# A change to a kernel

A Trainium2 kernel in raw Bass. Each change is traced through the code before it is run; then its result is given, and at the end why.

## The inputs

From the reference program:

~~~python
kernel_name = 'mk_adaln_d1_jaxref_r4_1663d6'
~~~

The reference program's inputs, by name, type and shape:

~~~text
L0_attn_hidden_states: float32 [2, 2048, 512]
L0_attn_in_proj_w: float32 [2048, 512]
L0_attn_conv_w: float32 [1024, 1, 4]
L0_attn_conv_b: float32 [1024]
L0_attn_x_proj_w: float32 [160, 1024]
L0_attn_dt_proj_w: float32 [1024, 128]
L0_attn_dt_proj_b: float32 [1024]
L0_attn_A_log: float32 [1024, 16]
L0_attn_D: float32 [1024]
L0_attn_out_proj_w: float32 [512, 1024]
L0_ffn_factors: float32 [8, 512, 512]
L0_ffn_bias: float32 [512]
L0_c: float32 [2, 512]
L0_wmod: float32 [512, 3072]
~~~

## The kernel

This version passes the check below. Parts that the changes do not touch are left out, as marked.

~~~python
from contextlib import ExitStack
import itertools
import math
import concourse.bass as bass
from concourse import mybir
F32 = mybir.dt.float32
ALU = mybir.AluOpType
ACT = mybir.ActivationFunctionType
P = 128
BATCH, SEQ, DIM = 2, 2048, 512
E, N, TAPS, RANK_DT = 1024, 16, 4, 128
RANK = 8
EPS = 1e-5
ROWS = 256
LB = ROWS // P
CHUNKS = BATCH * SEQ // ROWS
KD = DIM // P
KE = E // P
PAIRS = KE // 2
UNITS = N * PAIRS
STEPS = UNITS // 2
BANKS = 3
QUAD = 4
QUADS = UNITS // QUAD
UB_RING = 3
# ... lines 26 to 29 left out
DT_PAIRS = 5
# ... lines 31 to 33 left out
POOLED = FIRST_POOL + ON_POOL * (CHUNKS - 2) + LAST_POOL
# ... lines 35 to 38 left out
SA, CA, SB, CB = range(4)
STAGED = [0, 1, 2, 5, 3, 4]
# ... lines 41 to 43 left out
def wait(eng, sem, value):
    if value > 0:
        eng.wait_ge(sem, value)
# ... lines 47 to 51 left out
    quad, i = quad_of(unit)
# ... lines 53 to 69 left out
    for unit in ALL_UNITS:
# ... lines 71 to 80 left out
FIRST_SLOT = slot_table()
# ... lines 82 to 84 left out
    before = quad - 1
# ... lines 86 to 88 left out
def build(nc, x, win_m, xp_t, dt_t, wo_t, chan, cond_t, wmod, factors, bias, out):
# ... lines 90 to 96 left out
    bc_dram = nc.dram_tensor("bc_scratch", (2, 2, N * ROWS), F32).ap()
    with ExitStack() as ctx:
        def sb(name, shape):
            return ctx.enter_context(nc.sbuf_tensor(name, shape, F32))
        def bank(name):
            return ctx.enter_context(nc.psum_tensor(name, [P, 512], F32))
        def sem(name):
            return ctx.enter_context(nc.semaphore(name))
# ... lines 105 to 110 left out
        ga = sb("ga", [P, BATCH, DIM])
        gb = sb("gb", [P, BATCH, DIM])
        ident = sb("ident", [P, P])
# ... lines 114 to 119 left out
        cond_h = sb("cond_h", [P, KD, BATCH])
# ... lines 121 to 130 left out
        hc = sb("hc", [P, KE, ROWS])
        dtr = tanh_s[:, 0:ROWS]
        bc_s = tanh_s[0:2 * N, ROWS:2 * ROWS]
# ... lines 134 to 138 left out
        b_all = sb("b_all", [P, N, ROWS])
        c_all = sb("c_all", [P, N, ROWS])
        ub = sb("ub", [P, UB_RING, QUAD, 2, ROWS])
# ... lines 142 to 144 left out
        carry = [sb(f"carry{i}", [P, N, KE]) for i in range(BATCH)]
        seam = [sb(f"seam{i}", [P, N, PAIRS]) for i in range(2)]
        y_rows = sb("y_rows", [P, LB, E])
        xc = sb("xc", [P, LB, DIM])
        yg = sb("yg", [P, KE, ROWS])
        z2 = pre_z[:, 0:LB * DIM].rearrange("p (t d) -> p t d", t=LB)
        h2T = xa[:, :, :].rearrange("p t d -> p (t d)").rearrange("p (k r) -> p k r", k=KD)
# ... lines 152 to 158 stand in the diff
        decay = [bank(f"decay{i}") for i in range(BANKS)]
        y_bank = bank("y_bank")
        bank_a = [bank(f"bank_a{i}") for i in range(2)]
        bank_c = [bank(f"bank_c{i}") for i in range(2)]
        ub_made, decay_made, scanned = sem("ub_made"), sem("decay_made"), sem("scanned")
        turned_d, turned_p = sem("turned_d"), sem("turned_p")
        multiplied, pooled, carried = sem("multiplied"), sem("pooled"), sem("carried")
        skip_turned, y_copied = sem("skip_turned"), sem("y_copied")
        ub_product, seam_decay, seam_made, seam_zeroed = sem("ub_product"), sem("seam_decay"), sem("seam_made"), sem("seam_zeroed")
        a_full = [sem(f"a_full{i}") for i in range(2)]
        a_free = [sem(f"a_free{i}") for i in range(2)]
        c_full = [sem(f"c_full{i}") for i in range(2)]
        c_free = [sem(f"c_free{i}") for i in range(2)]
        xa_loaded, bn_a, stats_a, norm_a, z_a = sem("xa_loaded"), sem("bn_a"), sem("stats_a"), sem("norm_a"), sem("z_a")
        pre_made, tap_done, tanh_h_made, skip_made = sem("pre_made"), sem("tap_done"), sem("tanh_h_made"), sem("skip_made")
        pair_read = sem("pair_read")
        dt_made, u_made = sem("dt_made"), sem("u_made")
        h_loaded = [sem(f"h_loaded{i}") for i in range(H_TILES)]
        z_loaded = [sem(f"z_loaded{i}") for i in range(Z_TILES)]
        h_used, z_used = sem("h_used"), sem("z_used")
        bc_stored, h_copied = sem("bc_stored"), sem("h_copied")
        b_loaded = [sem(f"b_loaded{i}") for i in range(2)]
        c_loaded = [sem(f"c_loaded{i}") for i in range(2)]
        fac_added = sem("fac_added")
        xc_loaded, bn_c, stats_c, norm_c, z_c = sem("xc_loaded"), sem("bn_c"), sem("stats_c"), sem("norm_c"), sem("z_c")
        tanh_g_made, o_scaled, f_scaled, out_stored = sem("tanh_g_made"), sem("o_scaled"), sem("f_scaled"), sem("out_stored")
        small_loaded, xp_loaded, late_loaded = sem("small_loaded"), sem("xp_loaded"), sem("late_loaded")
        stage_loaded = [sem(f"stage_loaded{i}") for i in range(2)]
# ... lines 187 to 193 stand in the diff
        a_jobs, a_frees, c_jobs = A_JOBS[0] * CHUNKS, A_FREES * CHUNKS, C_JOBS * (CHUNKS - 1)
        block = ctx.enter_context(nc.Block())
        def h_lane(c, q):
            return bank_c[q % 2] if c == 0 and q >= 2 else bank_a[q % 2]
        def rounds(one_round):
            for c in range(CHUNKS):
                one_round(c, c % 2, (c + 1) // 2 if c + 1 < CHUNKS else None, (c - 1) // 2 if c else None)
        @block.sync
        def _(sp):
            def load_stage(j):
                if j >= 2:
                    sp.wait_ge(stage_used[j % 2], j // 2)
                sp.dma_start(staged[j % 2], wmod_v[STAGED[j]]).then_inc(stage_loaded[j % 2], 16)
            def store_bc(c, par):
                sp.wait_ge(a_free[1], A_FREES * c + 4)
                sp.dma_start(bc_dram[par].rearrange("i (n r) -> (i n) r", n=N), bc_s[:, :]).then_inc(bc_stored, 16)
            def load_b(c, par, h):
                if c:
                    sp.wait_ge(ub_made, QUADS * c - 2 * (1 - h))
                sp.wait_ge(bc_stored, 16 * c + 16)
                n0 = h * N // 2
                src = bc_dram[par, 0:1, n0 * ROWS:(n0 + N // 2) * ROWS].to_broadcast([P, N * ROWS // 2])
                sp.dma_start(b_all[:, n0:n0 + N // 2, :].rearrange("p n r -> p (n r)"), src).then_inc(b_loaded[h], 16)
            def load_c(c, par, h):
                if c:
                    sp.wait_ge(multiplied, products_after(UNITS * c - (1 if h else N // 2 + 1)))
                    sp.wait_ge(pooled, QUADS * c - 2 * (1 - h))
                sp.wait_ge(bc_stored, 16 * c + 16)
                n0 = h * N // 2
                src = bc_dram[par, 1:2, n0 * ROWS:(n0 + N // 2) * ROWS].to_broadcast([P, N * ROWS // 2])
                sp.dma_start(c_all[:, n0:n0 + N // 2, :].rearrange("p n r -> p (n r)"), src).then_inc(c_loaded[h], 16)
# ... lines 225 to 249 left out
            load_stage(0)
            load_stage(1)
# ... lines 252 to 256 left out
            sp.wait_ge(a_full[0], 1)
            sp.dma_start(xa[:, :, :], x_rows[1, 0]).then_inc(xa_loaded, 16)
            for m in range(H_TILES, KE):
# ... lines 260 to 280 stand in the diff
            def one_round(c, par, la, lc):
                if c:
                    load_z(c - 1, 7)
                    load_c(c, par, 1)
                if c >= 2:
                    store_out(c - 2, par, (c - 2) // 2)
# ... lines 287 to 298 stand in the diff
                    for m in range(H_TILES):
                        load_h(c + 2, m)
                    store_bc(c + 1, 1 - par)
                    load_b(c + 1, 1 - par, 0)
                for m in (3, 4):
                    load_z(c, m)
                if la is not None:
                    if c + 2 < CHUNKS:
                        load_xa(c + 2)
                    load_b(c + 1, 1 - par, 1)
                    load_c(c + 1, 1 - par, 0)
                for m in (5, 6):
                    load_z(c, m)
            def store_out(c, par, lc):
                for t in range(LB):
                    sp.wait_ge(c_free[t], C_JOBS * (c + 1))
                sp.dma_start(out_rows[par, lc], xc[:, :, :]).then_inc(out_stored, 16)
# ... lines 316 to 319 left out
            sp.dma_start(xc[:, :, :], x_rows[1, CHUNKS // 2 - 1]).then_inc(xc_loaded, 16)
# ... lines 321 to 326 left out
        def _(pool):
# ... lines 328 to 340 left out
            def deviations(c, mv, nrm, done, normed, used):
                pool.wait_ge(done, c + 1)
                wait(pool, used, c)
                pool.tensor_tensor(nrm[:, 0, :], mv[:, :, 1], small[:, 1, :], ALU.add).then_inc(normed, 1)
# ... lines 345 to 349 left out
                deviations(c, mv_c, nrm_c, stats_c, norm_c, z_c)
            def make_u(c, q):
                pair, k = PAIRS * c + q, slice(2 * q, 2 * q + 2)
# ... lines 353 to 359 stand in the diff
                pool.tensor_tensor(seam[par][:, :, :], seam[par][:, :, :], odd, ALU.mult).then_inc(seam_made, 1)
            def make_ub(quad):
                c, g = quad // QUADS, quad % QUADS
# ... lines 363 to 400 stand in the diff
                k, slot = POOLED[quad], FIRST_SLOT[quad]
                part = state_p[:, slot:slot + k, :, :]
                pool.tensor_tensor(part, part, c_all[:, n + QUAD - k:n + QUAD, :].unsqueeze(2).to_broadcast([P, k, 2, ROWS]),
                                   ALU.mult).then_inc(pooled, 1)
            def add_factor(r):
                pool.wait_ge(late_loaded, 48)
# ... lines 407 to 414 stand in the diff
                for g in range(QUADS):
                    quad = QUADS * c + g
                    if la is not None and g == 0:
                        norm_before(c + 1)
                    if lc is not None and g == 9:
                        norm_after(c - 1)
                    if quad + UB_RING - 1 < QUADS * CHUNKS:
                        make_ub(quad + UB_RING - 1)
                    multiply_c(quad)
                    if g in (0, 2, 3):
                        make_u(c, max(g, 1))
                    if c == 0 and 3 <= g < 3 + RANK - 1:
                        add_factor(g - 2)
                    if la is not None and g == 12:
                        make_u(c + 1, 0)
            rounds(one_round)
            for t in range(LB):
# ... lines 432 to 434 left out
                pool.tensor_tensor(nrm_c[:, 0, t:t + 1], mv_c[:, t, 1:2], small[:, 1, 0:1], ALU.add).then_inc(norm_l, 1)
# ... lines 436 to 438 left out
        def _(act):
            def keep_carry(unit):
                quad, i = quad_of(unit)
                pair, n = parts(unit)
                q, kept, k = pair % PAIRS, carry[pair // PAIRS % 2], POOLED[quad]
                if on_dve(unit):
                    act.wait_ge(multiplied, products_after(unit))
                    src = decay[bank_of[unit]][:, :].rearrange("p (j r) -> p j r", j=2)[:, :, ROWS - 1]
                    dst = kept[:, n, 2 * q:2 * q + 2]
                else:
# ... lines 449 to 451 left out
                    src = state_p[:, FIRST_SLOT[quad]:FIRST_SLOT[quad] + k, :, ROWS - 1]
                    dst = kept[:, n + 1 - k:n + 1, 2 * q:2 * q + 2]
                act.activation(dst, src, ACT.Copy).then_inc(carried, 1)
            def decays(unit):
                pair, n = parts(unit)
# ... lines 457 to 489 left out
            def copy_h(c, par, q):
                i, bk = q % 2, h_lane(c, q)
                h = bk[:, :].rearrange("p (j r) -> p j r", j=2)
                pair = slice(2 * q, 2 * q + 2)
# ... lines 494 to 516 left out
            def skip(c, q):
                pair = PAIRS * c + q
                act.wait_ge(a_free[q % 2], A_FREES * c + 2 + q // 2)
                wait(act, skip_turned, pair - 1)
                for j in range(2):
                    e = 2 * q + j
                    last = act.activation(skipped[:, q % 2, j, :], hc[:, e, :], ACT.Identity, scale=ch[:, e, SKIP:SKIP + 1])
                last.then_inc(skip_made, 1)
            def copy_y(pair):
                c, q = pair // PAIRS, pair % PAIRS
                act.wait_ge(turned_p, N // QUAD * (pair + 1))
                if pair == 0:
                    act.wait_ge(stage_used[0], len(STAGED) // 2)
# ... lines 530 to 533 left out
            def copy_dt(c):
                act.wait_ge(a_full[0], A_JOBS[0] * c + 4)
                act.activation(dtr[:, :], bank_a[0][:, 0:ROWS], ACT.Copy).then_inc(a_free[0], 1)
            def copy_bc(c):
                act.wait_ge(a_full[1], A_JOBS[1] * c + 4)
                wait(act, bc_stored, 16 * c)
                act.activation(bc_s[:, :], bank_a[1][0:2 * N, 0:ROWS], ACT.Copy).then_inc(a_free[1], 1)
            def soft_dt(c, q):
                pair = PAIRS * c + q
                act.wait_ge(a_full[q % 2], A_JOBS[q % 2] * c + 5 + q // 2)
                wait(act, u_made, pair - DT_PAIRS + 1)
                wait(act, decay_made, N * (pair - DT_PAIRS + 1))
                for j in range(2):
                    e, src = 2 * q + j, bank_a[q % 2][:, j * ROWS:(j + 1) * ROWS]
                    last = act.activation(dt[:, pair % DT_PAIRS, j, :], src, ACT.Softplus, bias=ch[:, e, DT_B:DT_B + 1])
                last.then_inc(dt_made, 1)
            def seam_decays(c, par):
                act.wait_ge(dt_made, PAIRS * c + PAIRS)
                wait(act, ub_made, QUADS * (c - 1))
                for q in range(PAIRS):
                    e, slot = 2 * q + 1, (PAIRS * c + q) % DT_PAIRS
                    last = act.activation(seam[par][:, :, q], decay_rate[:, e, :], ACT.Exp, scale=dt[:, slot, 1, 0:1])
                last.then_inc(seam_decay, 1)
            def tanh_gate(c, q):
                act.wait_ge(c_full[q % 2], C_JOBS * c + q // 2 + 1)
                if q == 0:
                    act.wait_ge(bc_stored, 16 * (c + 2))
# ... lines 561 to 564 left out
                act.activation(tanh_s[:, :], bank_c[q % 2][:, :], ACT.Tanh, scale=0.5).then_inc(tanh_g_made, 1)
            def tanh_gate_last(q):
                act.wait_ge(a_full[q % 2], a_jobs + q // 2 + 1)
                if q == 0:
                    act.wait_ge(bc_stored, 16 * CHUNKS)
                    act.wait_ge(a_full[1], a_jobs)
                    act.wait_ge(c_free[1], C_JOBS * (FINAL - 1) + 2)
                else:
                    act.wait_ge(a_free[(q - 1) % 2], a_frees + (q - 1) // 2 + 1)
                act.activation(tanh_s[:, :], bank_a[q % 2][:, :], ACT.Tanh, scale=0.5).then_inc(tanh_g_made, 1)
            def z_after(c):
                if c + 2 < CHUNKS:
                    act.wait_ge(tap_done, 6 * PAIRS * (c + 3))
                normalize(c, nrm_c, xc, z2, norm_c, z_c)
            def modulate_after(c, par, j):
                act.wait_ge(c_full[j], C_JOBS * c + 6)
                if j == 0 and c < CHUNKS - 2:
# ... lines 582 to 593 stand in the diff
            z_before(0)
            act.wait_ge(mods_made, 2)
# ... lines 596 to 599 left out
            copy_h(0, 0, 0)
            for q in range(1, PAIRS):
# ... lines 602 to 613 stand in the diff
                    pair = 2 * step // N
                    decays(2 * step)
                    if 2 * s % N == 4 and pair:
                        copy_y(pair - 1)
                    if la is not None:
                        if s == 5:
                            if c == 0:
                                act.wait_ge(stage_used[1], 2)
# ... lines 622 to 626 left out
                        if s in (23, 27):
                            soft_dt(c + 1, 2 * (s // 27))
# ... lines 629 to 639 stand in the diff
                        if s == 3:
                            z_before(c + 1)
# ... lines 642 to 647 left out
                        if s in (19, 29):
                            skip(c + 1, s // 29)
                        if s == 28:
                            seam_decays(c + 1, 1 - par)
                    if lc is not None:
# ... lines 653 to 656 left out
                        if s == 21:
                            act.wait_ge(mods_made, 4)
# ... lines 659 to 671 left out
            for t in range(LB):
                act.wait_ge(a_full[t], a_jobs + 5)
                for k in range(KD):
                    made = act.activation(h2T[:, k, t * P:(t + 1) * P], bank_a[t][:, k * P:(k + 1) * P], ACT.Identity,
                                          bias=mods[:, SB, k, last_par:last_par + 1],
                                          scale=mods[:, CB, k, last_par:last_par + 1])
                made.then_inc(h2_made, 1)
        @block.tensor
        def _(pe):
            def turn_skip(pair):
                pe.wait_ge(skip_made, pair + 1)
                wait(pe, y_copied, pair)
                for j in range(2):
                    for t in range(LB):
                        at = (2 * t + j) * P
# ... lines 687 to 689 left out
            def turn_state(tile, last_of_pair):
                for j in range(2):
                    for t in range(LB):
                        at = (2 * t + j) * P
# ... lines 694 to 707 left out
            def turn_states(step):
                quad = step // 2
                first = quad % (N // QUAD) == 0
# ... lines 711 to 765 left out
            def expand_dt(c, q):
                pe.wait_ge(a_free[q % 2], A_FREES * c + 4)
                if q >= 2:
                    pe.wait_ge(dt_made, PAIRS * c + q - 1)
                for j in range(2):
                    m = 2 * q + j
                    last = pe.matmul(bank_a[q % 2][:, j * ROWS:(j + 1) * ROWS], dtw[:, m * P:(m + 1) * P], dtr[:, :],
                                     start=True, stop=True)
                last.then_inc(a_full[q % 2], 1)
# ... lines 775 to 830 left out
            def turn_sums_last(q):
                pe.wait_ge(y_copied, PAIRS * FINAL + q + 1)
                pe.wait_ge(a_free[q % 2], a_frees + 2 + q // 2)
                for j in range(2):
                    for t in range(LB):
                        m = 2 * q + j
                        made = pe.transpose(bank_a[q % 2][:, j * ROWS + t * P:j * ROWS + (t + 1) * P],
                                            y_rows[:, t, m * P:(m + 1) * P], ident[:, :])
                made.then_inc(a_full[q % 2], 1)
            def project_out_last(t, q):
                if q == 0:
                    pe.wait_ge(c_free[t], c_jobs)
                pe.wait_ge(a_free[q % 2], a_frees + 3 + q // 2)
                for k in (2 * q, 2 * q + 1):
                    made = pe.matmul(bank_c[t][:, :], yg[:, k, t * P:(t + 1) * P], wo[:, k, :],
                                     start=(k == 0), stop=(k == KE - 1))
                made.then_inc(c_full[t] if q == PAIRS - 1 else sums_out, 1)
            def turn_z_last(t):
                pe.wait_ge(z_l, t + 1)
                pe.wait_ge(a_free[t], a_frees + 4)
# ... lines 851 to 896 stand in the diff
                project_h(0, 0, q, 0)
                project_h(0, 0, q, 1)
# ... lines 899 to 901 left out
            project_b_c(0, 0)
            project_b_c(0, 1)
# ... lines 904 to 919 stand in the diff
                            pe.wait_ge(late_loaded, 48)
                            pe.wait_ge(bias_scaled, 1)
                            pe.wait_ge(fac_added, 16 * (RANK - 1))
                    if la is not None:
# ... lines 924 to 998 left out
            for t in range(LB):
                pe.wait_ge(c_free[t], c_jobs + 1)
                pe.matmul(bank_c[t][:, :], ones_row[:, :], bias_row[:, :], start=True, stop=False)
                turn_z_last(t)
            for t in range(LB):
                pe.wait_ge(h2_made, t + 1)
                for k in range(KD):
                    made = pe.matmul(bank_c[t][:, :], h2T[:, k, t * P:(t + 1) * P], ffn[:, k, :],
                                     start=False, stop=(k == KD - 1))
                made.then_inc(c_full[t], 1)
        @block.vector
        def _(dve):
            def scan(unit):
                quad, i = quad_of(unit)
                pair, n = parts(unit)
# ... lines 1014 to 1022 stand in the diff
                else:
                    if i == QUAD - POOLED[quad]:
                        wait(dve, turned_p, turned_before(quad))
                    dst = state_p[:, FIRST_SLOT[quad] + i - QUAD + POOLED[quad], :, :].rearrange("p j r -> p (j r)")
                dve.tensor_tensor_scan(dst, bk[:, :],
                                       ub[:, quad % UB_RING, i, :, :].rearrange("p j r -> p (j r)"),
                                       carried_in[:, n, 2 * q:2 * q + 1], ALU.mult, ALU.add).then_inc(scanned, 1)
            def multiply_c(unit):
# ... lines 1031 to 1037 stand in the diff
                dve.tensor_tensor(sc_d[:, i % D_RING, :, :], bk[:, :].rearrange("p (j r) -> p j r", j=2),
                                  c_all[:, n:n + 1, :].to_broadcast([P, 2, ROWS]), ALU.mult).then_inc(multiplied, 1)
            def stats(c, src, stat, bn, used):
                wait(dve, used, c)
                for t in range(LB):
                    last = dve.bn_stats(stat[:, t, :], src[:, t, :])
                last.then_inc(bn, 1)
            def means(c, stat, mv, bn, done, normed):
                dve.wait_ge(bn, c + 1)
                wait(dve, normed, NORMS * c)
# ... lines 1048 to 1050 left out
            def shifts(c, mv, nrm, normed):
                dve.wait_ge(normed, NORMS * c + 2)
                for t in range(LB):
                    dve.tensor_scalar(nrm[:, 1, t:t + 1], mv[:, t, 0:1], nrm[:, 0, t:t + 1], -1.0,
                                      ALU.mult, ALU.mult).then_inc(normed, 1)
# ... lines 1056 to 1058 left out
            def taps(c, q):
                bk = h_lane(c, q)
                dve.wait_ge(pre_made, PAIRS * c + q + 1)
                for k in range(TAPS - 1):
                    for j in range(2):
                        e, part = 2 * q + j, bk[:, j * ROWS:(j + 1) * ROWS]
                        if k:
                            dve.wait_ge(tap_done, 6 * (4 * c + q) + 2 * (k - 1) + j + 1)
                        dve.scalar_tensor_tensor(out=part, in0=pre[q % 2][:, j, k:k + ROWS], scalar=conv[:, e, k:k + 1],
                                                 in1=part, op0=ALU.mult, op1=ALU.add).then_inc(tap_done, 1)
            def silu_before(c, q):
                dve.wait_ge(tanh_h_made, PAIRS * c + q + 1)
                wait(dve, skip_made, PAIRS * (c - 1) + q + 1)
                wait(dve, u_made, PAIRS * (c - 1) + q + 1)
                dve.scalar_tensor_tensor(out=hc[:, 2 * q:2 * q + 2, :].rearrange("p k r -> p (k r)"), in0=tanh_s[:, :],
                                         scalar=1.0, in1=h_lane(c, q)[:, :], op0=ALU.add,
                                         op1=ALU.mult).then_inc(a_free[q % 2], 1)
            def silu_gate(c, q):
                if q == 0 and c:
                    dve.wait_ge(c_full[1], C_JOBS * (c - 1) + 5)
                dve.wait_ge(tanh_g_made, PAIRS * c + q + 1)
                dve.scalar_tensor_tensor(out=yg[:, 2 * q:2 * q + 2, :].rearrange("p k r -> p (k r)"), in0=tanh_s[:, :],
                                         scalar=1.0, in1=bank_c[q % 2][:, :], op0=ALU.add,
                                         op1=ALU.mult).then_inc(c_free[q % 2], 1)
            def silu_gate_last(q):
# ... lines 1084 to 1086 left out
                dve.scalar_tensor_tensor(out=yg[:, 2 * q:2 * q + 2, :].rearrange("p k r -> p (k r)"), in0=tanh_s[:, :],
                                         scalar=1.0, in1=bank_a[q % 2][:, :], op0=ALU.add,
                                         op1=ALU.mult).then_inc(a_free[q % 2], 1)
            def gate_sums_last(q):
                dve.wait_ge(a_full[q % 2], a_jobs + 3 + q // 2)
                part = yg[:, 2 * q:2 * q + 2, :].rearrange("p k r -> p (k r)")
                dve.tensor_tensor(part, bank_a[q % 2][:, :], part, ALU.mult).then_inc(a_free[q % 2], 1)
            def gate_sums(c, q):
                dve.wait_ge(c_full[q % 2], C_JOBS * c + 3 + q // 2)
                part = yg[:, 2 * q:2 * q + 2, :].rearrange("p k r -> p (k r)")
                dve.tensor_tensor(part, bank_c[q % 2][:, :], part, ALU.mult).then_inc(c_free[q % 2], 1)
            def residual_mixer(c, par, t):
# ... lines 1099 to 1101 left out
                dve.tensor_tensor(bank_c[t][:, :], bank_c[t][:, :], ga[:, par, :], ALU.mult).then_inc(o_scaled, 1)
                dve.wait_ge(o_scaled, LB * c + t + 1)
                dve.tensor_tensor(xc[:, t, :], bank_c[t][:, :], xc[:, t, :], ALU.add).then_inc(c_free[t], 1)
            def stats_after(c):
                dve.wait_ge(c_free[0], C_JOBS * c + 5)
                dve.wait_ge(c_free[1], C_JOBS * c + 5)
                stats(c, xc, stat_c, bn_c, stats_c)
            def scale_ffn(c, par, t):
                dve.wait_ge(c_full[t], C_JOBS * c + 7)
# ... lines 1111 to 1139 stand in the diff
            dve.wait_ge(prep, 1)
            dve.tensor_scalar(cond_h[:, :, :], cond_s[:, :, :], 0.5, None, ALU.mult).then_inc(prep, 1)
            dve.tensor_scalar(conv[:, :, :], ch[:, :, 0:TAPS + 1], 0.5, None, ALU.mult).then_inc(prep, 1)
# ... lines 1143 to 1145 left out
            copy_mod_rows(0)
            copy_mod_rows(1)
            copy_mods(0, SA)
            copy_mods(1, CA)
            dve.wait_ge(prep, 2)
            dve.tensor_copy(cond_all, cond_h[:, :, :].unsqueeze(3).to_broadcast([P, KD, BATCH, P])).then_inc(prep, 1)
            dve.wait_ge(rate_exp, 1)
            dve.tensor_scalar(decay_rate[:, :, :], decay_rate[:, :, :], -1.0, None, ALU.mult).then_inc(prep, 1)
# ... lines 1154 to 1156 left out
            taps(0, 0)
            for q in range(1, PAIRS):
                taps(0, q)
# ... lines 1160 to 1165 stand in the diff
                    unit = UNITS * c + 2 * s
                    scan(unit)
                    if unit:
                        multiply_c(unit - 1)
                    if unit % UNITS in EARLY:
# ... lines 1171 to 1177 stand in the diff
                    if lc is not None and s == 19:
                        shifts(c - 1, mv_c, nrm_c, norm_c)
                    scan(unit + 1)
# ... lines 1181 to 1190 stand in the diff
                                              ALU.mult).then_inc(bias_scaled, 1)
                    if lc is not None:
                        if s in (1, 3, 5):
# ... lines 1194 to 1244 left out
def kernel(**inputs):
# ... lines 1246 to 1251 left out
    at = {k.removeprefix("L0_"): np.asarray(v) for k, v in inputs.items()}
# ... lines 1253 to 1265 left out
~~~

## The check

Each version is built for the chip and then run in the instruction-level simulator with its race detector on. The run must end, and the outputs must be finite and agree with the reference within bounds. A version can fail by a data race, a semaphore race, a deadlock, NaN or inf, wrong values, a read of memory that it has not written, or a refusal by the build. The simulator fills memory that was never written with NaN and refuses most reads of bytes that still belong to an earlier tile.

## Change 1, to the kernel above

~~~diff
--- before.py
+++ after.py
@@ -152,7 +152,9 @@
         stat_c = sb("stat_c", [P, LB, 6])
         mv_c = sb("mv_c", [P, LB, 2])
         nrm_c = sb("nrm_c", [P, 2, LB])
+        warm = sb("warm", [P, 1])
         mod_row = [hc[0:BATCH, 2 * j:2 * j + 2, :].rearrange("p k r -> p (k r)") for j in range(2)]
+        mod_row += [xc[0:BATCH, j, :] for j in range(2)]
         staged = [y_rows[:, :, :].rearrange("p t e -> p (t e)").rearrange("p (k d) -> p k d", k=KD),
                   yg[:, :, :].rearrange("p k r -> p (k r)").rearrange("p (k d) -> p k d", k=KD)]
         cond_all = hT[1][:, :, :].rearrange("p k (b q) -> p k b q", b=BATCH)
@@ -187,7 +189,7 @@
         stage_used = [sem(f"stage_used{i}") for i in range(2)]
         consts_made, rate_exp, cond_tanh, prep = sem("consts_made"), sem("rate_exp"), sem("cond_tanh"), sem("prep")
         bias_scaled, mods_copied, mods_turned = sem("bias_scaled"), sem("mods_copied"), sem("mods_turned")
-        b_first, ub_first = sem("b_first"), sem("ub_first")
+        b_spread, b_first, c_first, ub_first = sem("b_spread"), sem("b_first"), sem("c_first"), sem("ub_first")
         sums_out, norm_l, shift_l, z_l, h2_made = sem("sums_out"), sem("norm_l"), sem("shift_l"), sem("z_l"), sem("h2_made")
         mods_made, rows_abs, rows_sign, rows_made, ident_set = sem("mods_made"), sem("rows_abs"), sem("rows_sign"), sem("rows_made"), sem("ident_set")
         last_par = FINAL % 2
@@ -260,21 +262,24 @@
                 load_h(0, m)
             load_stage(2)
             load_stage(3)
+            store_bc(0, 0)
+            sp.wait_ge(bc_stored, 16)
+            def load_quad(dst, i, at, loaded):
+                src = bc_dram[0, i:i + 1, at * QUAD * ROWS:(at + 1) * QUAD * ROWS].to_broadcast([P, QUAD * ROWS])
+                sp.dma_start(dst[:, at * QUAD:(at + 1) * QUAD, :].rearrange("p n r -> p (n r)"), src).then_inc(loaded, 16)
+            load_quad(b_all, 0, 1, b_loaded[0])
+            load_quad(c_all, 1, 0, c_first)
+            load_quad(c_all, 1, 1, c_loaded[0])
+            load_b(0, 0, 1)
+            load_c(0, 0, 1)
+            load_quad(b_all, 0, 0, b_first)
             for m in range(H_TILES):
                 load_h(1, m)
+            for j in range(4, len(STAGED)):
+                load_stage(j)
             sp.dma_start(wo[:, :, :], wo_v).then_inc(late_loaded, 16)
             sp.dma_start(ffn[:, :, :], fac_v[0]).then_inc(late_loaded, 16)
             sp.dma_start(bias_row[:, :], bias.rearrange("(a d) -> a d", a=1)).then_inc(late_loaded, 16)
-            store_bc(0, 0)
-            sp.wait_ge(bc_stored, 16)
-            first = QUAD * ROWS
-            sp.dma_start(b_all[:, 0:QUAD, :].rearrange("p n r -> p (n r)"),
-                         bc_dram[0, 0:1, 0:first].to_broadcast([P, first])).then_inc(b_first, 16)
-            sp.dma_start(b_all[:, QUAD:N // 2, :].rearrange("p n r -> p (n r)"),
-                         bc_dram[0, 0:1, first:2 * first].to_broadcast([P, first])).then_inc(b_loaded[0], 16)
-            load_c(0, 0, 0)
-            load_b(0, 0, 1)
-            load_c(0, 0, 1)
             def load_xa(c):
                 sp.wait_ge(c_full[0], C_JOBS * (c - 2) + 1)
                 sp.dma_start(xa[:, :, :], x_rows[c % 2, c // 2]).then_inc(xa_loaded, 16)
@@ -287,12 +292,9 @@
                 for m in range(Z_TILES):
                     load_z(c, m)
                 if lc is not None:
-                    sp.wait_ge(rows_made, 2 * BATCH)
+                    sp.wait_ge(mods_turned, 4)
                     wait(sp, out_stored, 16 * (c - 1))
                     sp.dma_start(xc[:, :, :], x_rows[1 - par, lc]).then_inc(xc_loaded, 16)
-                if c == 0:
-                    for j in range(4, len(STAGED)):
-                        load_stage(j)
                 if la is not None:
                     for m in range(H_TILES, KE):
                         load_h(c + 1, m)
@@ -353,7 +355,7 @@
                 pool.wait_ge(dt_made, pair + 1)
                 pool.tensor_tensor(u[:, pair % U_PAIRS, :, :], dt[:, pair % DT_PAIRS, :, :], hc[:, k, :], ALU.mult).then_inc(u_made, 1)
             def make_seam(c, par):
-                pool.wait_ge(seam_decay, c + 1)
+                pool.wait_ge(seam_decay, c)
                 if c >= 2:
                     pool.wait_ge(carried, carries_after(UNITS * (c - 1) - 1))
                 odd = carry[par][:, :, :].rearrange("p n (q j) -> p n q j", j=2)[:, :, :, 1]
@@ -363,38 +365,29 @@
                 q, n, slot = QUAD * g // N, QUAD * g % N, quad % UB_RING
                 if n == 0:
                     pool.wait_ge(u_made, PAIRS * c + q + 1)
+                if quad == N // QUAD:
+                    pool.wait_ge(b_first, 16)
                 if q == 0 and n % (N // 2) == 0 or quad == 1:
                     pool.wait_ge(b_loaded[2 * n // N], 16 * c + 16)
                 wait(pool, scanned, QUAD * (quad - UB_RING + 1))
                 pool.tensor_tensor(ub[:, slot, :, :, :],
                                    u[:, (PAIRS * c + q) % U_PAIRS, :, :].unsqueeze(1).to_broadcast([P, QUAD, 2, ROWS]),
                                    b_all[:, n:n + QUAD, :].unsqueeze(2).to_broadcast([P, QUAD, 2, ROWS]),
-                                   ALU.mult).then_inc(ub_product, 1)
+                                   ALU.mult).then_inc(ub_product if c else ub_made, 1)
+                if c == 0:
+                    return
                 if g == 0:
                     make_seam(c, c % 2)
-                    pool.wait_ge(seam_made, c + 1)
-                pool.wait_ge(ub_product, quad)
+                    pool.wait_ge(seam_made, c)
+                pool.wait_ge(ub_product, quad - QUADS + 1)
                 first = ub[:, slot, :, 1, 0]
                 pool.tensor_tensor(first, first, seam[c % 2][:, n:n + QUAD, q], ALU.add).then_inc(ub_made, 1)
-            def make_first_ub():
-                pool.wait_ge(u_made, 1)
-                pool.wait_ge(b_first, 16)
-                half = QUAD // 2
-                for i in range(2):
-                    ns = slice(half * i, half * i + half)
-                    pool.tensor_tensor(ub[:, 0, ns, :, :], u[:, 0:1, :, :].to_broadcast([P, half, 2, ROWS]),
-                                       b_all[:, ns, :].unsqueeze(2).to_broadcast([P, half, 2, ROWS]),
-                                       ALU.mult).then_inc(ub_first, 1)
-                    if i == 0:
-                        make_seam(0, 0)
-                        pool.wait_ge(seam_made, 1)
-                    pool.wait_ge(ub_first, 2 * i + 1)
-                    part = ub[:, 0, ns, 1, 0]
-                    pool.tensor_tensor(part, part, seam[0][:, ns, 0], ALU.add).then_inc(ub_first if i == 0 else ub_made, 1)
             def multiply_c(quad):
                 c, g = quad // QUADS, quad % QUADS
                 n = QUAD * g % N
-                if g < N // QUAD:
+                if quad == 0:
+                    pool.wait_ge(c_first, 16)
+                elif g < N // QUAD:
                     pool.wait_ge(c_loaded[2 * n // N], 16 * c + 16)
                 pool.wait_ge(scanned, QUAD * (quad + 1))
                 pool.wait_ge(carried, carries_after(QUAD * quad + QUAD - 1))
@@ -407,8 +400,6 @@
                 wait(pool, fac_added, 16 * (r - 1))
                 pool.dma_start(ffn[:, :, :], fac_v[r], accum_op=ALU.add).then_inc(fac_added, 16)
             norm_before(0)
-            make_u(0, 0)
-            make_first_ub()
             for quad in range(1, UB_RING - 1):
                 make_ub(quad)
             def one_round(c, par, la, lc):
@@ -582,12 +573,10 @@
                     act.wait_ge(a_full[0], A_JOBS[0] * (c + 2) + 1)
                     act.wait_ge(a_full[1], A_JOBS[1] * (c + 2) + 1)
                 modulate(bank_c[j], h2T, j, par, SB, CB).then_inc(c_free[j], 1)
-            def rows_absolute(i):
-                act.wait_ge(stage_used[i], 2)
-                wait(act, rows_made, BATCH * i)
+            def rows_absolute(i, factor):
                 for b in range(BATCH):
-                    last = act.activation(xc[:, b, :], bank_c[b][:, :], ACT.Abs)
-                last.then_inc(rows_abs, 1)
+                    act.wait_ge(rows_sign, BATCH * i + b + 1)
+                    act.activation(bank_c[b][:, :], bank_c[b][:, :], ACT.Abs, scale=2.0 * factor).then_inc(rows_abs, 1)
             act.wait_ge(small_loaded, 32)
             act.activation(decay_rate[:, :, :], ch[:, :, A_AT:], ACT.Exp).then_inc(rate_exp, 1)
             act.activation(cond_s[:, :, :], cond[:, :, :], ACT.Tanh, scale=0.5).then_inc(cond_tanh, 1)
@@ -602,12 +591,12 @@
                 copy_h(0, 0, q)
                 tanh_before(0, q - 1)
             tanh_before(0, PAIRS - 1)
+            act.activation(warm[:, :], ident[:, 0:1], ACT.Softplus)
             copy_bc(0)
             copy_dt(0)
-            for q in range(PAIRS):
-                soft_dt(0, q)
+            soft_dt(0, 0)
+            soft_dt(0, 1)
             act.wait_ge(prep, 5)
-            seam_decays(0, 0)
             def one_round(c, par, la, lc):
                 for s in range(STEPS):
                     step = STEPS * c + s
@@ -629,11 +618,16 @@
                             soft_dt(c + 1, 2 * (s // 27) + 1)
                     if lc is not None and s == 22:
                         modulate_after(c - 1, 1 - par, 1)
+                    if c == 0 and s == 1:
+                        skip(0, 0)
+                    if c == 0 and s == 2:
+                        soft_dt(0, 2)
+                        soft_dt(0, 3)
                     decays(2 * step + 1)
-                    if c == 0 and s in (0, 1):
-                        skip(0, s)
-                    if c == 0 and s in (2, 5):
-                        rows_absolute(s // 4)
+                    if c == 0 and s == 2:
+                        skip(0, 1)
+                    if c == 0 and s in (1, 5):
+                        rows_absolute(s // 4, (0.5, RANK ** -0.5)[s // 4])
                     if s in (6, 14):
                         skip(c, 2 + s // 14)
                     if la is not None:
@@ -851,46 +845,50 @@
                 for k in range(KD):
                     made = pe.transpose(bank_a[t][:, k * P:(k + 1) * P], z2[:, t, k * P:(k + 1) * P], ident[:, :])
                 made.then_inc(a_full[t], 1)
-            def mod_columns(j):
-                pe.wait_ge(stage_loaded[j % 2], 16 * (j // 2 + 1))
-                if j == 5:
-                    pe.wait_ge(mods_made, 3)
-                if j == 4:
+            def spread_b(i):
+                if i == 0:
+                    pe.wait_ge(a_free[1], 4)
+                for j in range(2):
+                    n = 2 * i + j
+                    last = pe.matmul(bank_c[i][:, j * ROWS:(j + 1) * ROWS], ident[0:2 * N, n:n + 1].to_broadcast([2 * N, P]),
+                                     bc_s[:, :], start=True, stop=True)
+                last.then_inc(b_spread, 1)
+            def row_mods(j):
+                i = j % 2
+                pe.wait_ge(stage_loaded[i], 16 * (j // 2 + 1))
+                if j >= 2:
                     pe.wait_ge(rows_made, 2 * BATCH)
+                for k in range(KD):
+                    last = pe.matmul(bank_c[i][0:BATCH, :], cond_h[:, k, :], staged[i][:, k, :],
+                                     start=(k == 0), stop=(k == KD - 1))
+                last.then_inc(stage_used[i], 1)
+            def turn_mods(i):
+                pe.wait_ge(mods_copied, i + 1)
                 for m in range(KD):
-                    for k in range(KD):
-                        last = pe.matmul(bank_c[0][:, m * BATCH:(m + 1) * BATCH], staged[j % 2][:, k, m * P:(m + 1) * P],
-                                         cond_h[:, k, :], start=(k == 0), stop=(k == KD - 1))
-                last.then_inc(stage_used[j % 2], 1)
-            def first_mods(j):
-                pe.wait_ge(stage_loaded[j], 16)
-                for k in range(KD):
-                    last = pe.matmul(bank_c[j][0:BATCH, :], cond_h[:, k, :], staged[j][:, k, :],
-                                     start=(k == 0), stop=(k == KD - 1))
-                last.then_inc(stage_used[j], 1)
-            def turn_mods(j):
-                pe.wait_ge(mods_copied, j + 1)
-                for m in range(KD):
-                    last = pe.matmul(bank_c[j][:, m * BATCH:(m + 1) * BATCH], mod_row[j][:, m * P:(m + 1) * P],
+                    last = pe.matmul(bank_c[i % 2][:, m * BATCH:(m + 1) * BATCH], mod_row[i][:, m * P:(m + 1) * P],
                                      ident[0:BATCH, 0:BATCH], start=True, stop=True)
                 last.then_inc(mods_turned, 1)
             def mod_rows(j, b):
                 pe.wait_ge(stage_loaded[j % 2], 16 * (j // 2 + 1))
                 if j == 2:
-                    pe.wait_ge(mods_made, 2)
                     pe.wait_ge(prep, 4)
-                wait(pe, rows_made, BATCH * (j - 2))
+                    if b:
+                        pe.wait_ge(ub_made, 1)
+                    else:
+                        pe.wait_ge(ub_first, 2)
+                else:
+                    pe.wait_ge(rows_made, b + 1)
                 for k in range(KD):
                     last = pe.matmul(bank_c[b][:, :], cond_all[:, k, b, :], staged[j % 2][:, k, :],
                                      start=(k == 0), stop=(k == KD - 1))
                 if b == BATCH - 1:
                     last.then_inc(stage_used[j % 2], 1)
             pe.wait_ge(prep, 2)
-            first_mods(0)
+            row_mods(0)
             pe.wait_ge(consts_made, 3)
             turn_x(0, 0)
             turn_x(0, 1)
-            first_mods(1)
+            row_mods(1)
             turn_mods(0)
             turn_mods(1)
             for q in range(PAIRS):
@@ -904,16 +902,25 @@
             for q in range(2, PAIRS):
                 project_b_c(0, q)
                 project_dt(0, q)
-            for q in range(PAIRS):
-                expand_dt(0, q)
+            spread_b(0)
+            expand_dt(0, 0)
+            expand_dt(0, 1)
+            spread_b(1)
+            expand_dt(0, 2)
+            expand_dt(0, 3)
+            mod_rows(2, 0)
+            mod_rows(2, 1)
             def one_round(c, par, la, lc):
                 for s in range(STEPS):
                     turn_states(STEPS * c + s)
                     if c == 0:
-                        if s in (0, 1, 3, 4):
-                            mod_rows(2 + s // 3, s % 3)
-                        if s in (6, 8):
-                            mod_columns(1 + s // 2)
+                        if s == 3:
+                            mod_rows(3, 0)
+                            mod_rows(3, 1)
+                        if s in (7, 8):
+                            row_mods(s - 3)
+                        if s in (10, 11):
+                            turn_mods(s - 8)
                         if s == 26:
                             pe.wait_ge(mods_made, 4)
                             pe.wait_ge(rows_made, 2 * BATCH)
@@ -1014,9 +1021,9 @@
                 q, carried_in = pair % PAIRS, carry[pair // PAIRS % 2]
                 bk = decay[bank_of[unit]]
                 dve.wait_ge(decay_made, unit + 1)
-                if unit == 0:
-                    dve.wait_ge(ub_first, 2)
-                elif i == 0 or unit == QUAD // 2:
+                if unit < QUAD - 1:
+                    dve.wait_ge(ub_first, unit + 1)
+                elif i == 0 or unit == QUAD - 1:
                     dve.wait_ge(ub_made, quad + 1)
                 if on_dve(unit):
                     dst = bk[:, :]
@@ -1031,7 +1038,9 @@
                 if not on_dve(unit):
                     return
                 n, i, bk = unit % N, products_after(unit) - 1, decay[bank_of[unit]]
-                if unit % UNITS < N:
+                if unit < QUAD:
+                    dve.wait_ge(c_first, 16)
+                elif unit % UNITS < N:
                     dve.wait_ge(c_loaded[2 * n // N], 16 * (unit // UNITS) + 16)
                 wait(dve, turned_d, i - D_RING + 1)
                 dve.wait_ge(scanned, unit + 1)
@@ -1111,29 +1120,32 @@
                 dve.tensor_tensor(bank_c[t][:, :], bank_c[t][:, :], gb[:, par, :], ALU.mult).then_inc(f_scaled, 1)
                 dve.wait_ge(f_scaled, LB * c + t + 1)
                 dve.tensor_tensor(xc[:, t, :], bank_c[t][:, :], xc[:, t, :], ALU.add).then_inc(c_free[t], 1)
-            def copy_mods(j, kind):
-                if j >= 2:
-                    dve.wait_ge(stage_used[j % 2], j // 2 + 1)
-                else:
-                    dve.wait_ge(mods_turned, j + 1)
+            def copy_mods(i, kind):
+                dve.wait_ge(mods_turned, i + 1)
                 dst = mods[:, kind, :, :].rearrange("p k b -> p (k b)")
                 one = 1.0 if kind in (CA, CB) else 0.0
-                src = bank_c[j if j < 2 else 0][:, 0:KD * BATCH]
-                dve.tensor_scalar(dst, src, one, None, ALU.add).then_inc(mods_made, 1)
-            def copy_mod_rows(j):
-                dve.wait_ge(stage_used[j], 1)
-                dve.tensor_copy(mod_row[j], bank_c[j][0:BATCH, :]).then_inc(mods_copied, 1)
+                dve.tensor_scalar(dst, bank_c[i % 2][:, 0:KD * BATCH], one, None, ALU.add).then_inc(mods_made, 1)
+            def copy_mod_rows(i):
+                dve.wait_ge(stage_used[i % 2], 3 if i >= 2 else 1)
+                dve.tensor_copy(mod_row[i], bank_c[i % 2][0:BATCH, :]).then_inc(mods_copied, 1)
+            def sign_rows(i, gates):
+                for b in range(BATCH):
+                    dve.wait_ge(stage_used[i], 2)
+                    dve.tensor_scalar(gates[:, b, :], bank_c[b][:, :], 0.0, -0.5, ALU.is_ge, ALU.add).then_inc(rows_sign, 1)
             def clamp_rows(i, gates, factor):
-                dve.wait_ge(rows_abs, i + 1)
                 for b in range(BATCH):
-                    n = 2 * BATCH * i + 2 * b
-                    g = gates[:, b, :]
-                    dve.tensor_scalar(g, bank_c[b][:, :], 0.0, 2.0 * factor, ALU.is_ge, ALU.mult).then_inc(rows_sign, 1)
-                    dve.wait_ge(rows_sign, n + 1)
-                    dve.tensor_scalar(g, g, -factor, None, ALU.add).then_inc(rows_sign, 1)
-                    dve.wait_ge(rows_sign, n + 2)
-                    dve.scalar_tensor_tensor(out=g, in0=xc[:, b, :], scalar=0.25, in1=g, op0=ALU.max,
-                                             op1=ALU.mult).then_inc(rows_made, 1)
+                    dve.wait_ge(rows_abs, BATCH * i + b + 1)
+                    dve.scalar_tensor_tensor(out=gates[:, b, :], in0=bank_c[b][:, :], scalar=0.5 * factor, in1=gates[:, b, :],
+                                             op0=ALU.max, op1=ALU.mult).then_inc(rows_made, 1)
+            def make_first_u():
+                dve.wait_ge(dt_made, 1)
+                dve.tensor_tensor(u[:, 0, :, :], dt[:, 0, :, :], hc[:, 0:2, :], ALU.mult).then_inc(u_made, 1)
+            def make_first_ub(n):
+                dve.wait_ge(u_made, 1)
+                dve.wait_ge(b_spread, n // 2 + 1)
+                b_row = bank_c[n // 2][:, n % 2 * ROWS:(n % 2 + 1) * ROWS]
+                dve.tensor_tensor(ub[:, 0, n, :, :], u[:, 0, :, :], b_row.unsqueeze(1).to_broadcast([P, 2, ROWS]),
+                                  ALU.mult).then_inc(ub_made if n == QUAD - 1 else ub_first, 1)
             dve.wait_ge(cond_tanh, 1)
             dve.scalar_tensor_tensor(out=cond_s[:, :, :], in0=cond_s[:, :, :], scalar=1.0, in1=cond[:, :, :],
                                      op0=ALU.add, op1=ALU.mult).then_inc(prep, 1)
@@ -1160,6 +1172,9 @@
                 silu_before(0, q - 1)
             silu_before(0, PAIRS - 1)
             stats_before(1)
+            make_first_u()
+            for n in range(QUAD):
+                make_first_ub(n)
             dve.wait_ge(seam_zeroed, 1)
             def one_round(c, par, la, lc):
                 for s in range(STEPS):
@@ -1171,7 +1186,7 @@
                         multiply_c(unit)
                     if la is not None and s == 0:
                         means(c + 1, stat_a, mv_a, bn_a, stats_a, norm_a)
-                    if la is not None and s == 1:
+                    if la is not None and s == (1 if c else 2):
                         shifts(c + 1, mv_a, nrm_a, norm_a)
                     if lc is not None and s == 18:
                         means(c - 1, stat_c, mv_c, bn_c, stats_c, norm_c)
@@ -1181,10 +1196,14 @@
                     if unit % UNITS not in EARLY:
                         multiply_c(unit)
                     if c == 0:
-                        if s in (2, 5):
+                        if s in (0, 4):
+                            sign_rows(s // 4, (ga, gb)[s // 4])
+                        if s in (2, 6):
                             clamp_rows(s // 4, *[(ga, 0.5), (gb, RANK ** -0.5)][s // 4])
-                        if s in (7, 9):
-                            copy_mods(1 + s // 2, (SB, CB)[s // 9])
+                        if s in (8, 9):
+                            copy_mod_rows(s - 6)
+                        if s in (12, 13):
+                            copy_mods(s - 10, (SB, CB)[s - 12])
                         if s == 18:
                             dve.wait_ge(late_loaded, 48)
                             dve.tensor_scalar(bias_row[:, :], bias_row[:, :], math.sqrt(RANK), None,
~~~

### Trace

1. The hunks, in order.
- Buffers: a [P, 1] `warm`, and `mod_row[2..3]` in `xc[0:BATCH, j, :]`.
- Semaphores: `b_spread` and `c_first` added.
- Sync: the B and C rows are stored earlier and their first halves loaded by quads; `b_first` moves last; stages 4 and 5 move ahead of the rounds; the `xc` load waits for `mods_turned` 4.
- Pool: no seam at c = 0; `make_ub` increments `ub_made` directly there; `make_first_ub` and `make_u(0, 0)` are gone.
- Scalar: `rows_absolute` works in place in `bank_c`; softplus and skips are moved.
- Tensor: `spread_b`, `row_mods`, `turn_mods` and `mod_rows` use `bank_c`.
- Vector: `make_first_u`, `make_first_ub`, `sign_rows`, `clamp_rows`, and moved copies; `scan` uses `ub_first` for units 0 to 2 and `ub_made` from unit 3.

2. `warm` adds 4 bytes per partition before padding, so the space change is small. `warm` is written once and read by nothing. The activation reads `ident` after ScalarE has consumed PE results made behind `pe.wait_ge(consts_made, 3)`, so `ident` exists by then.

3. Is `mod_row[2..3]` in `xc` overwritten early? The first `xc` load is in round 1, where `lc` is 0, and it now waits `mods_turned` >= 4. The increments are `turn_mods(0)`, `(1)` before the rounds and `turn_mods(2)`, `(3)` at s = 10, 11. The fourth follows both last reads in PE order, so the load cannot land before them. The old user of `xc`, the `Abs` output, now stays in PSUM.

4. Is `spread_b` legal? The stationary operand is `ident[0:32, n:n+1]` broadcast to [32, 128], and the moving one is `bc_s`, [32, 256]. The output for each n is 256 fp32 columns of one bank, so two fill 512. Each has `start=True`; the second clears bits and not data, as the Trainium skill states for PSUM, so the first half keeps its values. `a_free[1]` >= 4 is the value that `store_bc` uses for a finished `copy_bc`. That bank was last read as `h_lane(0, 2)` or `(0, 3)`; the projections that consume `hc` stand before it on PE, but their waits are left out.

5. `bank_c` afterwards. `make_first_ub(0)` and `(1)` read `bank_c[0]` and raise `ub_first` to 1 and 2; `mod_rows(2, 0)` waits for 2. `make_first_ub(2)` raises `ub_first` to 3, and `make_first_ub(3)` raises `ub_made`; `mod_rows(2, 1)` waits `ub_made` >= 1. The question is whether only the Vector engine can supply that 1. Pool's `make_ub` now has `.then_inc(ub_product if c else ub_made, 1)`, so quad 1 on Pool also raises `ub_made`. This needs Pool's waits, run by hand.

6. Pool's opening is now `norm_before(0)` and `for quad in range(1, UB_RING - 1): make_ub(quad)`, which with `UB_RING` = 3 is quad 1 only. There c = 0, g = 1, q = 4 // 16 = 0, n = 4, slot = 1.
- `if n == 0: pool.wait_ge(u_made, ...)`: n is 4, so it is skipped.
- `if quad == N // QUAD`: 1 is not 4, skipped.
- `or quad == 1`: waits `b_loaded[0]` >= 16.
- `wait(pool, scanned, 4 * (1 - 3 + 1))`: -4, no wait.
The product then reads `u[:, 0, :, :]` and `b_all[:, 4:8, :]`.

7. Who writes `u[:, 0]`? Before the change Pool did, in `make_u(0, 0)`, and `make_first_ub` held `pool.wait_ge(u_made, 1)` ahead of quad 1. Both are deleted. Now the Vector engine writes it in `make_first_u`, after `dt_made` >= 1, and raises `u_made`. No wait on `u_made` remains on Pool before the read.

8. Could `b_loaded[0]` carry the order? Its DMA is `load_quad(b_all, 0, 1, b_loaded[0])`, after `store_bc(0, 0)` and `bc_stored` 16. `store_bc` waits only `a_free[1]` >= 4, that is `copy_bc`. ScalarE issues `copy_bc` ahead of `copy_dt` and `soft_dt(0, 0)`, so `dt` and then `u` follow the event on which the DMA hangs. The printed stage loads before it wait `stage_used` >= 1 from `row_mods(0)` and `row_mods(1)`, still earlier. `norm_before(0)` concerns the first statistics and precedes all this. No chain from `make_first_u` to Pool exists. The two DMAs may well take longer than the softplus path, since each carries a fixed cost near 2 µs, but that is timing and not an order.

9. The effect: a Vector write and a Pool read of `u[:, 0]` in SBUF are unordered. The same gap leaves step 5 open: Pool's quad 1 and the Vector engine's n = 3 both raise `ub_made` with no order, so `mod_rows(2, 1)` and `scan(3)` at >= 1 can be met by either. If Pool came first, `mod_rows(2, 1)` could overwrite `bank_c[1]` while it is being read. That is a semaphore race as a second fault.

10. Later Pool work: `make_u(0, 1)` runs after `multiply_c(0)`, which waits `scanned` >= 4; this comes after the Vector engine's `u_made`, so the counts 2, 3, 4 are in order. Quad 2 reads `u[:, 0]` without a `u_made` wait as well, ahead of `multiply_c(0)`, in the same unordered state.

11. Seams: `seam_decays` first runs for c = 1, and `make_seam(1)` waits `seam_decay` >= 1, `seam_made` >= 1. `ub_product` counts from quad 16 as `quad - 15`: 1. These agree.

12. Modulation: `stage_used[0]` goes 1 (`row_mods(0)`), 2 (`mod_rows(2, 1)`), 3 (`row_mods(4)`). `sign_rows` waits for 2 and `copy_mod_rows(2)` for 3. `rows_sign` and `rows_abs` run 1..4, and `mod_rows(3, b)` waits `rows_made` >= b + 1. Stage 4 waits `stage_used[0]` >= 2, met before the rounds' scans need the later loads. `sign_rows` at s = 0 needs `mod_rows(2, *)`, already queued ahead of the rounds; no cycle appears.

13. Weighing: the unordered read of `u[:, 0]` is present on every schedule. In a likely timing it is met when Pool starts quad 1, ahead of Pool's own `ub_made` increment, so the data race should be reported ahead of the semaphore race. If the read came early, it would find unwritten bytes, but the DMA path makes that less likely. The forecast is a failure by a data race on `u`, with the `ub_made` semaphore race as the nearest alternative.

Verdict before the run: it fails with a data race (chance of passing: 6 in 100).

### Result

The version failed with a data race.

~~~text
RaceCondition: Single-core race (core 0)
READ(u) without proper synchronization with prior op WRITE(u) which is DVE instruction #49, but this READ is only synchronized with DVE instructions through #46.
Prior Instruction I-19450 : DVE TensorTensor wait:S[dt_made]>=1 out=[dt.float32@u_set:[[1536, 128], [1, 512]]] in=[dt.float32@dt_set:[[2560, 128], [1, 512]], dt.float32@hc_set:[[2048, 128], [1, 512]]] op=AluOpType.mult  update:S[u_made]++1
Current Instruction I-973 :  PL TensorTensor wait:S[b_loaded0]>=16 out=[dt.float32@ub_set+2048:[[6144, 128], [1, 2048]]] in=[dt.float32@u_set:[[1536, 128], [0, 4], [1, 512]], dt.float32@b_all_set+1024:[[4096, 128], [256, 4], [0, 2], [1, 256]]] op=AluOpType.mult  update:S[ub_made]++1
~~~

## Trying a fix

Steps 7 and 9 found this: I-973 is Pool's quad 1 reading `u` behind `b_loaded0` only, I-19450 is `make_first_u`, DVE #49. Waiting for `ub_made` 1 covers it and also orders Pool's own increment; `u_made` 1 would leave step 9's second race.

~~~diff
--- before.py
+++ after.py
@@ -366,4 +366,6 @@
                 if n == 0:
                     pool.wait_ge(u_made, PAIRS * c + q + 1)
+                if quad == 1:
+                    pool.wait_ge(ub_made, 1)
                 if quad == N // QUAD:
                     pool.wait_ge(b_first, 16)
~~~

Only `make_first_ub(3)` can now supply the first `ub_made`, and it follows `make_first_u`, so Pool's reads of `u[:, 0]` in quads 1 to 3 are ordered. Pool's increment comes after the one counted by `scan(3)` and `mod_rows(2, 1)`. No printed wait makes the Vector opening depend on quad 1, so a cycle is unlikely. The main risk is a fault hidden behind left-out lines, such as the reuse of `bank_c`. Chance of passing: 85 in 100.

The patched version passed the check.

The pass confirms that this one wait orders the read; that `u_made` 1 alone would leave a second race was not tested, and the patched version was not run on a chip. It is a cure. Pool's quad 1 gives up its overlap with the Vector engine's four first products; for `u` itself it needs none of them, only `make_first_u`. `u_made` 1 there, with a separate count for `make_first_ub(3)` and each wait on `ub_made` lowered to match, would be another place.

## Why change 1 failed

The deciding rule is the Trainium skill's: engines run independently, and only semaphores order them. Before the change `make_u(0, 0)` and quad 1 both ran on Pool, and `make_first_ub` held `pool.wait_ge(u_made, 1)`; that call of `make_u` and `make_first_ub` were deleted. For `ub_made`, an increment that a wait does not count is safe once it is ordered after the wait, or after the increments that the wait counts. A chip could read stale `u`, though the DMA delay may usually hide it; not run.

The trace in hindsight. Steps 6 to 8 decided it, and they hold: they find quad 1 without a `u_made` wait and show that `b_loaded[0]` follows `copy_bc` only.

Step 10's "in the same unordered state" for quad 2 is unproved: `norm_before(c + 1)` stands ahead of that `make_ub`, and its body, which is left out, likely waits for Vector statistics made after `u`. Step 4 rested on left-out projection waits, and step 13's likely timing was a guess.

The semaphore race of steps 5 and 9 was not reported, since the run stopped at the data race. The patched version removes its ground as well: Pool cannot raise `ub_made` until the Vector engine has.

To carry over. When a producer moves from the consumer's own engine to another, or the block holding its wait is deleted, check each read left on the old engine for a wait that follows the new write; a DMA wait counts only if its chain passes through that write, or through a later compute instruction or drain of the writing engine. Check also whether a semaphore now has increments from two unordered engines.
